# A change to a kernel

A Trainium2 kernel in Tile. Each change is traced through the code before it is run; then its result is given, and at the end why.

## The inputs

The reference program's inputs, by name, type and shape:

~~~text
x: float32 [16, 112, 256]
ctx_1024: float32 [16, 375, 256]
mask_BxS2_bf1: bool [16, 375]
mask_1x1xSxS2_ik1: int32 [1, 1, 112, 375]
g_xattn: float32 [4]
g_ffn: float32 [4]
L0_xattn_wq: float32 [256, 256]
L0_xattn_bq: float32 [256]
L0_xattn_wk: float32 [256, 256]
L0_xattn_bk: float32 [256]
L0_xattn_wv: float32 [256, 256]
L0_xattn_bv: float32 [256]
L0_xattn_ln_g: float32 [256]
L0_xattn_ln_b: float32 [256]
L0_xattn_kan_base_w: float32 [256, 256]
L0_xattn_kan_spline_w: float32 [256, 256, 8]
L0_xattn_kan_spline_scaler: float32 [256, 256]
L0_ffn_Wq: float32 [256, 256]
L0_ffn_routers: float32 [255, 256]
L0_ffn_leaf_keys: float32 [256, 256]
L0_ffn_leaf_values: float32 [256, 256]
L0_ffn_Wout_w: float32 [256, 256]
L0_ffn_Wout_b: float32 [256]
L1_xattn_Wq: float32 [1024, 256]
L1_xattn_Wkv: float32 [2048, 256]
L1_xattn_Wout: float32 [256, 1024]
L1_xattn_b_out: float32 [256]
L1_ffn_w1: float32 [8, 256, 128]
L1_ffn_b1: float32 [8, 128]
L1_ffn_w2: float32 [8, 128, 256]
L1_ffn_b2: float32 [8, 256]
L1_ffn_centroids: float32 [8, 256]
L1_ffn_w_route: float32 [8, 256]
L2_xattn_Wq: float32 [256, 256]
L2_xattn_bq: float32 [256]
L2_xattn_Wk: float32 [256, 256]
L2_xattn_bk: float32 [256]
L2_xattn_Wv: float32 [256, 256]
L2_xattn_bv: float32 [256]
L2_xattn_Wo: float32 [256, 256]
L2_xattn_bo: float32 [256]
L2_ffn_ln_w: float32 [256]
L2_ffn_Wg: float32 [256, 8]
L2_ffn_bg: float32 [8]
L2_ffn_W1a: float32 [8, 256, 1024]
L2_ffn_b1a: float32 [8, 1024]
L2_ffn_W1b: float32 [8, 256, 1024]
L2_ffn_b1b: float32 [8, 1024]
L2_ffn_W2: float32 [8, 1024, 256]
L2_ffn_b2: float32 [8, 256]
L3_xattn_Wq: float32 [256, 256]
L3_xattn_bq: float32 [256]
L3_xattn_Wk: float32 [256, 256]
L3_xattn_bk: float32 [256]
L3_xattn_Wv: float32 [256, 256]
L3_xattn_bv: float32 [256]
L3_xattn_Wo: float32 [256, 256]
L3_xattn_bo: float32 [256]
L3_ffn_w1: float32 [8, 704, 256]
L3_ffn_w2: float32 [8, 256, 704]
L3_ffn_w3: float32 [8, 704, 256]
L3_ffn_new_w1: float32 [1, 704, 256]
L3_ffn_new_w2: float32 [1, 256, 704]
L3_ffn_new_w3: float32 [1, 704, 256]
L3_ffn_gate_weight: float32 [8, 256]
L3_ffn_new_gate_weight: float32 [1, 256]
L3_ffn_gate_bias: float32 [1]
~~~

## The kernel

This version passes the check below. Parts that the changes do not touch are left out, as marked.

~~~python
from contextlib import ExitStack
import numpy as np
import concourse.bacc as bacc
import concourse.bass as bass
import concourse.tile as tile
from concourse import mybir
from concourse._compat import with_exitstack
from concourse.bass_utils import run_bass_kernel_spmd
from concourse.masks import make_identity, make_upper_triangular
F32 = mybir.dt.float32
U8 = mybir.dt.uint8
BF16 = mybir.dt.bfloat16
# ... lines 13 to 15 left out
AX = mybir.AxisListType
PSUM = bass.MemoryType.PSUM
P = 128
NB, S, KV, D = 16, 112, 375, 256
KC = 125
T = NB * S
NT = T // P
HT = NT // 2
GT = 4 * S
LN_EPS = 1e-5
MASKED = 2.0 ** 50
FMAX = 3.4028234663852886e38
# ... lines 28 to 31 left out
BK = 256
# ... lines 33 to 35 left out
_COLS = {}
def _col_layout():
    at = 0
# ... lines 39 to 43 left out
        _COLS[name] = (at, n)
        at += n
    return at
NCOL = _col_layout()
_ROWS = {}
def _row_layout():
    at = 0
# ... lines 51 to 54 left out
        _ROWS[name] = (at, n)
# ... lines 56 to 58 left out
C_M8, C_M9, C_KT, C_COS, C_SIN = 0, 64, 145, 520, 632
C_CEN = 744
NCON = 752
@with_exitstack
def flamingo_kernel(ctx, tc, a, out):
# ... lines 64 to 70 stand in the diff
    def wslot(name):
        return wpool.tile([P, 2048], F32, tag="w", name=name)
    def load_w(name, src=None):
        t = wslot(name)
        src = a[name] if src is None else src
        n = src.shape[1]
        nc.sync.dma_start(t[:, :n], src)
        return t
    def ps_pair(name):
        return psum.tile([P, 2, 512], F32, tag="s", name=name)
    def ps_pt(name):
        return psum.tile([P, 512], F32, tag="pt", name=name)
    def ps_o(name):
        return psum.tile([P, 512], F32, tag="o", name=name, bufs=1)
    def ps_mm(name):
        return psum.tile([P, 512], F32, tag="mm", name=name, bufs=1)
# ... lines 87 to 92 left out
    cols = const.tile([P, NCOL], F32, name="cols")
# ... lines 94 to 96 left out
    con = const.tile([P, NCON], F32, name="con")
# ... lines 98 to 100 left out
    hT = const.tile([P, 2, T], F32, name="hT")
    ident = const.tile([P, P], F32, name="ident")
    make_identity(nc, ident)
    ident_b = const.tile([P, P], BF16, name="ident_b")
    nc.vector.tensor_copy(ident_b, ident)
    def col(name, i=0):
        at, n = _COLS[name]
        return cols[:, at + i:at + i + 1]
    def cmat(name, k, n):
        at, _ = _COLS[name]
        return cols[:, at + k * n:at + (k + 1) * n]
# ... lines 112 to 117 stand in the diff
    nc.scalar.activation(gt, rows[:, g_at:g_at + 8], AF.Tanh)
    def g_x(i):
        return gt[:, i:i + 1]
    def g_f(i):
        return gt[:, 4 + i:5 + i]
    def inv_sqrt(pool, dst, src, eps, scale=1.0):
# ... lines 124 to 126 left out
    def to_hT(h, n0, n, scale_by=None):
# ... lines 128 to 138 left out
    def layernorm(pool, after=None, scale_by=None, keep=None):
        for half in range(2):
            n0 = half * HT
            st = pool.tile([P, HT, 6], F32, tag="st", name=f"st{half}", bufs=2)
# ... lines 143 to 162 left out
    def mm2(dst, lhs, rhs):
        for k in range(2):
            nc.tensor.matmul(dst, lhs(k), rhs(k), start=(k == 0), stop=(k == 1))
    def gated_add(pool, n, ps, g, bias):
        src = ps
        if bias is not None:
            t = pool.tile([P, D], F32, tag="oadd", name=f"oadd{n}", bufs=2)
            nc.vector.tensor_tensor(t, ps, bias, ALU.add)
            src = t
        nc.vector.scalar_tensor_tensor(x[:, n, :], src, g, x[:, n, :], ALU.mult, ALU.add)
    def context(pool, tag, b):
        cb = pool.tile([P, 2, KV], F32, tag="cb", name=f"{tag}cb{b}", bufs=2)
        nc.sync.dma_start(cb, cv[:, :, b * KV:(b + 1) * KV])
        return cb
# ... lines 177 to 193 left out
        mx = pool.tile([P, NT], F32, tag="gmx", name="gmx", bufs=1)
# ... lines 195 to 211 left out
        ps = ps_o(name)
# ... lines 213 to 215 left out
    def add_gated_biases(pool, gates, which):
        gT = pool.tile([8, T], F32, tag="gT", name="gT", bufs=1)
        for n0 in range(0, NT, 4):
            m = min(4, NT - n0)
            tp = ps_mm(f"gtp{n0}")
            for i in range(m):
                nc.tensor.transpose(tp[:8, i * P:(i + 1) * P], gates[:, n0 + i, :], ident)
            nc.scalar.copy(gT[:, n0 * P:(n0 + m) * P], tp[:8, :m * P])
        for n in range(NT):
            ps = ps_pt(f"gb{n}")
            nc.tensor.matmul(
                ps[:, :D], gT[:, n * P:(n + 1) * P], e_rows[:, which, :], start=True, stop=True
# ... lines 228 to 234 stand in the diff
        units = NB * nu
        def bank(t, name, n=1, bufs=1):
            shape = [P, 512] if n == 1 else [P, n, 512]
            return pp.tile(shape, F32, tag=t, name=f"{tag}{name}", bufs=bufs)
        made = {}
        def kv_tasks(w):
            b, un = divmod(w, nu)
            def k_part(c):
                if c == 0:
                    if un == 0:
                        made["cb", b] = context(pool, tag, b)
                    made["kT", w] = pool.tile(
                        [P, nc_, KV], F32, tag="kT", name=f"{tag}kT{w}", bufs=3
                    )
                ps = bank("mm", f"kps{w}_{c}", bufs=n_mm)
                mm2(ps[:, :KV], lambda k: wk(k, un * nc_ + c), lambda k: made["cb", b][:, k, :])
                k_out(made["kT", w][:, c, :], ps[:, :KV], c)
            def v_part(i):
                if i == 0:
                    made["v", w] = pool.tile([KC, 3, W], F32, tag="v", name=f"{tag}v{w}", bufs=3)
                ps = bank("mm", f"vps{w}_{i}", bufs=n_mm)
                mm2(ps[:KC, :W], lambda k: made["cb", b][:, k, i * KC:(i + 1) * KC],
                    lambda k: wv(k, un))
                if i == 1:
                    nc.scalar.copy(made["v", w][:, i, :], ps[:KC, :W])
                else:
                    nc.vector.tensor_copy(made["v", w][:, i, :], ps[:KC, :W])
            return [lambda c=c: k_part(c) for c in range(nc_)] + [
                lambda i=i: v_part(i) for i in range(3)]
        def q_tasks(G):
            n = qb * S
            def q_part(c):
                if c == 0:
                    made["qT", G] = pool.tile(
                        [P, nu * nc_, n], F32, tag="qT", name=f"{tag}qT{G}", bufs=2
                    )
                ps = bank("mm", f"qps{G}_{c}", bufs=n_mm)
                mm2(ps[:, :n], lambda k: wq(k, c), lambda k: hT[:, k, G * n:(G + 1) * n])
                q_out(made["qT", G][:, c, :], ps[:, :n], c, G)
            return [lambda c=c: q_part(c) for c in range(nu * nc_)]
# ... lines 275 to 291 left out
            mx = pool.tile([S, 2], F32, tag="mx", name=f"{tag}mx{w}_{p}", bufs=3)
            sums = pool.tile([S, 2], F32, tag="sums", name=f"{tag}sums{w}_{p}", bufs=3)
# ... lines 294 to 315 left out
        def by_keys(w, p):
            pe = made["pe", w, p]
            tp = bank("tp", f"tp{w}_{p}", 2)
            for j in range(2):
                for i in range(3):
                    nc.tensor.transpose(
                        tp[:KC, j, i * S:(i + 1) * S], pe[:, j, i * KC:(i + 1) * KC],
                        ident[:S, :S],
                    )
            pT = pool.tile([KC, 2, 3 * S], F32, tag="pT", name=f"{tag}pT{w}_{p}", bufs=3)
            made["pT", w, p] = pT
            if p % 2 == 0:
                nc.vector.tensor_copy(pT, tp[:KC, :, :3 * S])
            else:
                nc.scalar.copy(pT, tp[:KC, :, :3 * S])
        def values(w, p):
            if p == 0:
                made["po", w] = bank("po", f"po{w}")
            po, pT, v = made["po", w], made["pT", w, p], made["v", w]
            for i in range(3):
                for j in range(2):
                    c, p0 = where(p, j)
                    h = 2 * p + j
                    nc.tensor.matmul(
                        po[p0:p0 + hd, c * S:(c + 1) * S], v[:, i, h * hd:(h + 1) * hd],
                        pT[:, j, i * S:(i + 1) * S], start=i == 0, stop=i == 2,
                    )
            if p == 3:
                b, un = divmod(w, nu)
                late[:0] = unit_done(b, un, po, bank)
        late = []
# ... lines 347 to 349 left out
        for s in range(len(steps) + 3):
            if s < len(steps):
                w, p = steps[s]
                if p == 0:
                    if w % (nu * qb) == 0 and w + nu * qb < units:
                        late += q_tasks(w // (nu * qb) + 1)
                    if w + 1 < units:
                        late[:0] = kv_tasks(w + 1)
                scores(w, p)
            if late:
                late.pop(0)()
            if 2 <= s < len(steps) + 2:
# ... lines 362 to 570 stand in the diff
    make_upper_triangular(nc, tri_b, 1.0, diag=False)
    token_no = const.tile([P, NT], F32, name="token_no")
# ... lines 573 to 575 left out
    count = const.tile([P, P], F32, name="count")
# ... lines 577 to 584 left out
    dram = ctx.enter_context(tc.tile_pool(name="dram", bufs=1, space=bass.MemoryType.DRAM))
# ... lines 586 to 596 left out
        def small(shape, name, dt=F32, pool=pool):
# ... lines 598 to 647 left out
        one = small([P, NT, n_e], "one")
# ... lines 649 to 684 left out
        ps = ps_mm(f"{tag}slot")
# ... lines 686 to 697 left out
    def expert_blocks(pool, tag, n_e, weights, chunks, biased, ei, tok, gs, dst, scale_by=None):
# ... lines 699 to 766 left out
    def w3(t, at, n):
        return t[:, at:at + 2 * n].rearrange("p (k n) -> p k n", k=2)
    with tc.tile_pool(name="yT", bufs=1) as yTp:
        yT = yTp.tile([P, 2, T], F32, name="yT")
        wq, wk, wv, wbase = (w3(w_l0, i * 512, D) for i in range(4))
# ... lines 772 to 777 left out
        with tc.tile_pool(name="l0n", bufs=2) as pool:
            layernorm(pool)
        stage.close()
        with tc.tile_pool(name="l0x", bufs=2) as pool:
# ... lines 782 to 826 left out
            for b0 in range(0, NB, 4):
                for c in range(2):
                    tp = ps_pt(f"ytp{b0}_{c}")
                    for i in range(4):
                        nc.tensor.transpose(
                            tp[:, i * S:(i + 1) * S], y[:, b0 + i, c * P:(c + 1) * P], ident[:S, :S]
                        )
                    nc.vector.tensor_scalar(
                        yT[:, c, b0 * S:(b0 + 4) * S], tp[:, :GT], col("lng", c), col("lnb", c),
# ... lines 836 to 841 stand in the diff
                yb = yT[:, :, t0:t0 + 256]
                def add_terms(src, w, first, last):
                    for i in range(2):
                        for c in range(2):
                            nc.tensor.matmul(
                                acc[:, i, :D], src[:, c, i * P:(i + 1) * P], w(c),
# ... lines 848 to 852 left out
                for j in range(8):
# ... lines 854 to 866 left out
                    sp = pool.tile([P, 2, 256], F32, tag="sp", name=f"sp{t0}_{j}", bufs=3)
                    nc.vector.tensor_tensor(sp, s2, s1, ALU.subtract)
# ... lines 869 to 874 stand in the diff
        all3[n] = dram.tile([E3, *one], F32, name=f"all_{n}")
        for e in range(E3):
            tc.keep_in_program_order(
                nc.gpsimd.dma_start(all3[n][e], a[n][e] if e < 8 else a["new_" + n])
            )
    wq, wr, wl, wo = (w3(w_l0f, i * 512, D) for i in range(4))
    w_l1x = [load_w(n) for n in ("w_l1q", "w_l1k", "w_l1v", "w_l1o")]
    with tc.tile_pool(name="l0f", bufs=1) as pool:
        layernorm(pool)
        for half in range(2):
            qT = pool.tile([P, 2, HT * P], F32, tag="qT", name=f"fq{half}")
            gl = pool.tile([P, HT, 2 * P], F32, tag="gl", name=f"gl{half}")
            gr = pool.tile([P, HT, 2 * P], F32, tag="gr", name=f"gr{half}")
# ... lines 888 to 926 left out
            for s0 in range(0, HT * P, GT):
                for c in range(2):
                    ps = ps_mm(f"frp{half}_{s0}_{c}")
                    mm2(ps[:, :GT], lambda k: wl[:, k, c * P:(c + 1) * P],
                        lambda k: lT[:, k, s0:s0 + GT])
                    nc.vector.tensor_copy(rT[:, c, s0:s0 + GT], ps[:, :GT])
            for n in range(HT):
# ... lines 934 to 939 stand in the diff
    with tc.tile_pool(name="l1x", bufs=2) as pool, tc.tile_pool(
        name="a1ps", bufs=1, space=PSUM
    ) as pp:
        wq, wk, wv = (w.rearrange("p (k n) -> p k n", k=2) for w in w_l1x[:3])
        wo = w_l1x[3].rearrange("p (k n) -> p k n", k=8)
        def mask1(b):
            mu = pool.tile([S, KV], U8, tag="mu", name=f"mu{b}", bufs=2)
            nc.sync.dma_start(mu, a["mask1"][b].partition_broadcast(S))
            nm = pool.tile([S, KV], F32, tag="nm", name=f"nm{b}", bufs=2)
            nc.vector.tensor_scalar(nm, mu, -FMAX, FMAX, ALU.mult, ALU.add)
            return nm
        def q_out1(dst, ps, c, G):
            if c % 2:
                nc.scalar.activation(dst, ps, AF.Copy, scale=-0.125)
            else:
                nc.vector.tensor_scalar(dst, ps, -0.125, None, ALU.mult)
        def k_out1(dst, ps, c):
            if c % 2:
# ... lines 958 to 963 stand in the diff
            if b % 4 == 0 and un == 0:
                oT1[G] = pool.tile([P, 8, GT], F32, tag="oT", name=f"a1oT{G}", bufs=2)
            nc.scalar.copy(
                oT1[G][:, 4 * un:4 * un + 4, (b % 4) * S:(b % 4 + 1) * S],
                po[:, :4 * S].rearrange("p (c t) -> p c t", c=4),
            )
            def tile_of(n):
                ps = bank("mm", f"ops{n}", bufs=3)
                at = 0
                while at < P:
                    G_, c0 = divmod(n * P + at, GT)
                    m = min(P - at, GT - c0)
                    for k in range(8):
                        nc.tensor.matmul(
                            ps[at:at + m, :D], oT1[G_][:, k, c0:c0 + m], wo[:, k, :],
                            start=k == 0, stop=k == 7,
                        )
                    at += m
                gated_add(pool, n, ps[:, :D], g_x(1), row("bo1"))
            return [lambda n=n: tile_of(n) for n in range(NT)
                    if un == 1 and b * S < (n + 1) * P <= (b + 1) * S]
        attention8(
# ... lines 986 to 997 stand in the diff
            for n in range(HT):
                j_ = pool.tile([P, D], F32, tag="junk", name=f"junk{half}_{n}")
                at = half * HT + n
# ... lines 1001 to 1019 left out
        both = pool.tile([P, NT, 16], F32, name="both", bufs=1)
# ... lines 1021 to 1030 left out
        for e in range(E1):
            for t0, tn in BLOCKS:
# ... lines 1033 to 1035 left out
                nc.scalar.activation(hid[:, :tn], ps[:, :tn], AF.Gelu, bias=col("b1", e))
                for i in range(tn // P):
                    n = t0 // P + i
                    po = ps_pt(f"e1o{e}_{n}")
                    nc.tensor.matmul(
# ... lines 1041 to 1101 stand in the diff
                ss = pool.tile([P, HT], F32, tag="ss", name=f"ss{half}")
                for n in range(HT):
                    j_ = pool.tile([P, D], F32, tag="junk", name=f"junk2{half}_{n}")
# ... lines 1105 to 1119 left out
            two = pool.tile([P, NT, E2], F32, name="two", bufs=1)
            nc.vector.tensor_scalar(two, rk, 1.5, None, ALU.is_lt)
            gates = softmax_of(pool, lg, two, E2, g_f(2))
            ei, tok, gs = dispatch(pool, keep, "d2", rk, gates, E2)
# ... lines 1124 to 1129 stand in the diff
            ts = []
# ... lines 1131 to 1134 left out
            bias = biases.tile([P, 2, 1, 8], F32, tag="bias", name=f"bias2_{b}")
# ... lines 1136 to 1139 left out
        with tc.tile_pool(name="l2f", bufs=2) as pool:
# ... lines 1141 to 1143 left out
                store2, "lnw",
# ... lines 1145 to 1160 stand in the diff
        at = _COLS["bqP"][0]
        nc.vector.tensor_tensor(bqs, cols[:, at:at + 2], cols[:, at + 2:at + 4], ALU.add)
        m3i = pool.tile([S, KV], I32, name="m3i", bufs=1)
        nc.gpsimd.dma_start(m3i, a["mask3"])
        off = pool.tile([S, KV], F32, name="off", bufs=1)
        nc.vector.tensor_copy(off, m3i)
        least = pool.tile([S, 1], F32, name="least", bufs=1)
# ... lines 1168 to 1174 stand in the diff
            )
# ... lines 1176 to 1201 stand in the diff
            layernorm(pool, keep=hx)
# ... lines 1203 to 1216 left out
            two = pool.tile([P, NT, E3], F32, name="two", bufs=1)
# ... lines 1218 to 1233 left out
        with tc.tile_pool(name="l3f", bufs=2) as pool:
# ... lines 1235 to 1262 left out
    con = np.zeros((P, NCON), np.float32)
    for at, n in ((C_M8, 8), (C_M9, 9)):
# ... lines 1265 to 1269 left out
    cos, sin = np.cos(ang).astype(np.float32), np.sin(ang).astype(np.float32)
# ... lines 1271 to 1301 left out
    rot = _rotated()
    wq, wk = g["L2_xattn_Wq"].T, g["L2_xattn_Wk"].T
    bq, bk = g["L2_xattn_bq"], g["L2_xattn_bk"]
# ... lines 1305 to 1323 left out
    cols = {
        "bq0": _columns(g["L0_xattn_bq"]), "bk0": _columns(g["L0_xattn_bk"]),
        "lng": _columns(g["L0_xattn_ln_g"]), "lnb": _columns(g["L0_xattn_ln_b"]),
        "b1": _columns(g["L1_ffn_b1"]),
        "bqA": _columns(_in_slots(bq, bq)), "bqB": _columns(_in_slots(bq[rot], bq[rot])),
        "bkC": _columns(_in_slots(bk, bk[rot])),
# ... lines 1330 to 1349 left out
    arrays, args = {}, {}
    for name, v in _lay_out(inputs).items():
        arrays[f"in_{name}"] = v
        args[name] = nc.dram_tensor(
            f"in_{name}", v.shape, mybir.dt.from_np(v.dtype), kind="ExternalInput"
        ).ap()
# ... lines 1356 to 1360 left out
~~~

## The check

Each version is built for the chip and then run in the instruction-level simulator with its race detector on. The run must end, and the outputs must be finite and agree with the reference within bounds. A version can fail by a data race, a semaphore race, a deadlock, NaN or inf, wrong values, a read of memory that it has not written, or a refusal by the build. The simulator fills memory that was never written with NaN and refuses most reads of bytes that still belong to an earlier tile. Tile gives a tile its slot at its first write; tiles of one tag take their slots in the order in which the code first writes them, while other ready work may be reordered; a deadlock over slots is found when the kernel is built.

## Change 1, to the kernel above

~~~diff
--- before.py
+++ after.py
@@ -64,7 +64,7 @@
     nc = tc.nc
     const = ctx.enter_context(tc.tile_pool(name="const", bufs=1))
     wpool = ctx.enter_context(tc.tile_pool(name="wpool", bufs=6))
-    stage = ExitStack()
+    stage, kv_stage = ExitStack(), ExitStack()
     psum = None
     def banks(tag):
         return tc.tile_pool(name=f"{tag}ps", bufs=2, space=PSUM)
@@ -112,6 +112,15 @@
     def row(name, parts=P):
         at, n = _ROWS[name]
         return rows[:parts, at:at + n]
+    b2x = const.tile([P, 2, 2], F32, name="b2x")
+    qk_at = [_COLS[n][0] for n in ("bqA", "bkC")]
+    for h in range(8):
+        for i in range(2):
+            p0 = 32 * (h % 4)
+            nc.scalar.dma_start(
+                b2x[16 * h:16 * h + 16, i, :],
+                a["cols"][p0:p0 + 16, qk_at[i] + h // 4:qk_at[i] + 4:2],
+            )
     psum = stage.enter_context(banks("l0"))
     gt = const.tile([P, 8], F32, name="gt")
     g_at = _ROWS["gx"][0]
@@ -228,7 +237,7 @@
             )
             nc.vector.tensor_tensor(x[:, n, :], ps[:, :D], x[:, n, :], ALU.add)
     def attention8(pool, pp, tag, hd, nu, qb, wq, wk, wv, q_out, k_out, unit_done, n_sc, n_mm,
-                   mask_of=None):
+                   mask_of=None, beside=()):
         hc = P // hd
         nc_ = 8 // hc
         W = 8 * hd
@@ -362,209 +371,207 @@
                 by_keys(*steps[s - 2])
             if late:
                 late.pop(0)()
+            if s < len(beside):
+                beside[s]()
             if s >= 3:
                 values(*steps[s - 3])
             if late and (len(late) > 6 or s >= len(steps)):
                 late.pop(0)()
         for t in late:
             t()
-    ROUNDS = [(0, 3), (3, 6), (6, 8)]
-    def attention16(pool, pp, tag, q_out, k_done, wq, wk, wv, wo, bk, bv_at, bias, g,
-                    nm=None, maskT=None):
-        H = 8
-        units = 2 * NB
-        def bank(t, name, n=1):
-            shape = [P, 512] if n == 1 else [P, n, 512]
-            return pp.tile(shape, F32, tag=t, name=f"{tag}{name}")
+    def to_slots(dst, src):
+        for h in range(8):
+            p0 = 32 * (h % 4)
+            nc.sync.dma_start(dst[p0:p0 + 16, h // 4::2, :], src[16 * h:16 * h + 16, :, :])
+    half_on = [(r // 16) * 16 + (r + 8) % 16 for r in range(32)]
+    def rotary(pool, tag, dst, src, cos, sin, sign):
+        rot = pool.tile(list(src.shape), F32, tag="rot", name=f"rot{tag}", bufs=1)
+        nc.vector.stream_shuffle(rot, src, half_on)
+        nc.vector.scalar_tensor_tensor(rot, rot, sign, sin, ALU.mult, ALU.mult)
+        nc.vector.scalar_tensor_tensor(dst, src, sign, cos, ALU.mult, ALU.mult)
+        nc.vector.tensor_tensor(dst, dst, rot, ALU.add)
+    def kv_store(tag):
+        k = dram.tile([NB, P, 2, KV], F32, name=f"{tag}ks")
+        v = dram.tile([NB, KC, 3, 512], F32, name=f"{tag}vs")
+        return k, v
+    def keys_and_values(pool, tag, wk, wv, bk, store):
+        ks, vs = store
+        vts = [pool.tile([KC, 3, 16, 32], F32, name=f"{tag}v{i}", bufs=1) for i in range(2)]
+        for t in vts:
+            nc.gpsimd.memset(t, 1.0)
+        for b in range(NB):
+            cb = context(pool, tag, b)
+            kc = pool.tile([P, 2, KV], F32, tag="kc", name=f"{tag}kc{b}", bufs=2)
+            for c in range(2):
+                ps = ps_pt(f"{tag}kps{b}_{c}")
+                mm2(ps[:, :KV], lambda k: wk(k, c), lambda k: cb[:, k, :])
+                nc.scalar.activation(kc[:, c, :], ps[:, :KV], AF.Identity, bias=bk[:, c:c + 1])
+            nc.sync.dma_start(ks[b], kc)
+            vt = vts[b % 2]
+            for i0, n in ((0, 2), (2, 1)):
+                ps = ps_o(f"{tag}vps{b}_{i0}") if n == 2 else ps_mm(f"{tag}vps{b}_{i0}")
+                for i in range(n):
+                    mm2(ps[:KC, i * D:(i + 1) * D],
+                        lambda k: cb[:, k, (i0 + i) * KC:(i0 + i + 1) * KC], wv)
+                nc.scalar.copy(
+                    vt[:, i0:i0 + n, :, :16],
+                    ps[:KC, :n * D].rearrange("p (i h e) -> p i h e", i=n, h=16),
+                )
+            nc.sync.dma_start(vs[b], vt.rearrange("p i h e -> p i (h e)"))
+    def queries(pool, tag, wq, q_out):
+        qT = pool.tile([P, 4, T], F32, name=f"{tag}qT", bufs=1)
+        nc.gpsimd.memset(qT, 0.0)
+        def group(G):
+            qc = pool.tile([P, 2, GT], F32, tag="qc", name=f"{tag}qc{G}", bufs=4)
+            ps = ps_pair(f"{tag}qps{G}")
+            for c in range(2):
+                mm2(ps[:, c, :GT], lambda k: wq(k, c), lambda k: hT[:, k, G * GT:(G + 1) * GT])
+            rest = q_out(qc, ps, G)
+            def finish():
+                if rest is not None:
+                    rest()
+                to_slots(qT[:, :, G * GT:(G + 1) * GT], qc)
+            return finish
+        return qT, [group(G) for G in range(4)]
+    def attention16(pool, pp, tag, qT, finish_q, store, nm=None, maskT=None):
+        ks, vs = store
+        units = 4 * NB
+        oT = hT
         def fixed(shape, name, n, fill):
             ts = [pool.tile(shape, F32, name=f"{tag}{name}{i}", bufs=1) for i in range(n)]
             for t in ts:
                 nc.vector.memset(t, fill)
             return ts
         kTs = fixed([P, 4, KV], "kT", 3, 1.0)
-        qTs = fixed([P, 4, GT], "qT", 2, 0.0)
-        vs = fixed([KC, 3, 16, 32], "v", 3, 1.0)
-        mxs = fixed([S, H, 32], "mx", 2, 0.0)
+        mxs = fixed([S, 4, 32], "mx", 3, 0.0)
+        mi = pp.tile([P, 512], F32, name=f"{tag}mi", bufs=1)
+        M_MX, M_PO, M_OD, M_OT = 0, S, 2 * S, 2 * S + P
+        tiles = {}
+        def mm(*args, **kw):
+            tc.keep_in_program_order(nc.tensor.matmul(*args, **kw))
+        def tr(*args):
+            tc.keep_in_program_order(nc.tensor.transpose(*args))
+        def load(b):
+            to_slots(kTs[b % 3], ks[b])
+            tiles["v", b] = pool.tile([KC, 3, 512], F32, tag="v", name=f"{tag}v{b}", bufs=3)
+            nc.sync.dma_start(tiles["v", b], vs[b])
+        def cols_of(b):
+            return slice(b * S, (b + 1) * S)
+        def scores(u):
+            b, gr = divmod(u, 4)
+            kT, mx = kTs[b % 3], mxs[u % 3]
+            sc = pp.tile([P, 4, 512], F32, tag="sS", name=f"{tag}sc{u}", bufs=1)
+            for j in range(4):
+                p0 = 32 * j
+                mm(sc[:S, j, :KV], qT[p0:p0 + 32, gr, cols_of(b)], kT[p0:p0 + 32, gr, :],
+                   start=True, stop=True)
+            if nm is None:
+                nc.vector.tensor_reduce(mx[:, :, 16], sc[:S, :, :KV], AX.X, ALU.min)
+            else:
+                for j in range(4):
+                    ms = pool.tile([S, KV], F32, tag="ms", name=f"{tag}ms{u}_{j}", bufs=2)
+                    nc.vector.tensor_tensor_reduce(
+                        ms, sc[:S, j, :KV], nm, 1.0, FMAX, ALU.add, ALU.min, mx[:, j, 16:17]
+                    )
+        def maxima(u):
+            b, gr = divmod(u, 4)
+            tr(mi[:, M_MX:M_MX + S], mxs[u % 3].rearrange("p h r -> p (h r)"), ident[:S, :S])
+            qa = pool.tile([P, S], F32, tag="qa", name=f"{tag}qa{u}", bufs=3)
+            nc.vector.tensor_tensor(
+                qa, mi[:, M_MX:M_MX + S], qT[:, gr, cols_of(b)], ALU.subtract
+            )
+            tiles["qa", u] = qa
+        def slot(j, c):
+            at = (j - c) % 4 * S
+            return slice(at, at + S)
+        def by_keys(u):
+            b, gr = divmod(u, 4)
+            kT, qa = kTs[b % 3], tiles["qa", u]
+            st = pp.tile([P, 3, 512], F32, tag="sT", name=f"{tag}st{u}", bufs=1)
+            if maskT is not None:
+                for c in range(3):
+                    mm(st[:KC, c, :4 * S].rearrange("p (h t) -> p h t", h=4), ident_b[:KC, :KC],
+                       maskT[:, c * S:(c + 1) * S].unsqueeze(1).to_broadcast([KC, 4, S]),
+                       start=True, stop=False)
+            for t in range(4):
+                for c in range(3):
+                    j = (t + c) % 4
+                    p0 = 32 * j
+                    mm(st[:KC, c, slot(j, c)], kT[p0:p0 + 32, gr, c * KC:(c + 1) * KC],
+                       qa[p0:p0 + 32, :], start=maskT is None, stop=maskT is None or t == 3)
+            pT = pool.tile([KC, 3, 4 * S], F32, tag="pT", name=f"{tag}pT{u}", bufs=2)
+            nc.scalar.activation(pT, st[:KC, :, :4 * S], AF.Exp)
+            tiles["pT", u] = pT
+        def values(u):
+            b, gr = divmod(u, 4)
+            pT, v = tiles["pT", u], tiles["v", b]
+            for c in range(3):
+                for j in range(4):
+                    p0 = 32 * j
+                    h = 4 * gr + j
+                    mm(mi[p0:p0 + 32, M_PO:M_PO + S], v[:, c, 32 * h:32 * h + 32],
+                       pT[:, c, slot(j, c)], start=c == 0, stop=c == 2)
+            od = pool.tile([P, S], F32, tag="od", name=f"{tag}od{u}", bufs=2)
+            nc.scalar.copy(od, mi[:, M_PO:M_PO + S])
+            tiles["od", u] = od
+        def by_queries(u):
+            tr(mi[:S, M_OD:M_OD + P], tiles["od", u], ident)
+        def normalise(u):
+            p3 = mi[:S, M_OD:M_OD + P].rearrange("p (h r) -> p h r", h=4)
+            sums = pool.tile([S, 4], F32, tag="sums", name=f"{tag}sums{u}", bufs=2)
+            nc.vector.reciprocal(sums, p3[:, :, 16])
+            if u % 2 == 0:
+                tiles["o", u // 2] = pool.tile([S, P], F32, tag="o", name=f"{tag}o{u}", bufs=2)
+            o = tiles["o", u // 2][:, u % 2 * 64:u % 2 * 64 + 64]
+            nc.vector.tensor_tensor(
+                o.rearrange("p (h e) -> p h e", h=4), p3[:, :, :16],
+                sums.unsqueeze(2).to_broadcast([S, 4, 16]), ALU.mult,
+            )
+        def by_rows(w):
+            b, c = divmod(w, 2)
+            tr(mi[:, M_OT:M_OT + S], tiles["o", w], ident[:S, :S])
+            nc.scalar.copy(oT[:, c, cols_of(b)], mi[:, M_OT:M_OT + S])
+        finish_q[0]()
+        for b in range(2):
+            load(b)
+        for s in range(units + 6):
+            b = s // 4
+            if s % 4 == 0 and s < units:
+                if b + 2 < NB:
+                    load(b + 2)
+                if b % 4 == 1 and b < 13:
+                    finish_q[b // 4 + 1]()
+            if s < units:
+                scores(s)
+            if s >= 6 and s % 2 == 0:
+                by_rows(s // 2 - 3)
+            if 4 <= s < units + 4:
+                values(s - 4)
+            if 2 <= s < units + 2:
+                by_keys(s - 2)
+            if 4 <= s < units + 4:
+                by_queries(s - 4)
+            if 1 <= s < units + 1:
+                maxima(s - 1)
+            if 4 <= s < units + 4:
+                normalise(s - 4)
+    def outcome(pool, tag, wo, bv_at, bias, g):
         bvc = pool.tile([P, 2], F32, name=f"{tag}bvc", bufs=1)
         nc.sync.dma_start(bvc, a["rows"][bv_at:bv_at + D].rearrange("(c p) -> p c", p=P))
-        ps = bank("mm", "bias")
-        mm2(ps[:, :D], lambda k: bvc[:, k:k + 1].to_broadcast([P, P]), wo)
+        ps = ps_mm(f"{tag}bias")
+        mm2(ps[:, :D], lambda k: bvc[:, k:k + 1].to_broadcast([P, P]), lambda k: wo[:, k, :])
         brow = pool.tile([P, D], F32, name=f"{tag}brow", bufs=1)
         nc.vector.tensor_tensor(brow, ps[:, :D], row(bias), ALU.add)
-        def to_slots(dst, src):
-            for h in range(8):
-                p0 = 32 * (h % 4)
-                nc.sync.dma_start(dst[p0:p0 + 16, h // 4::2, :], src[16 * h:16 * h + 16, :, :])
-        def k_tasks(b):
-            held = {}
-            def k_part(c):
-                if c == 0:
-                    held["cb"] = context(pool, tag, b)
-                    held["kc"] = pool.tile([P, 2, KV], F32, tag="kc", name=f"{tag}kc{b}", bufs=1)
-                ps = bank("mm", f"kps{b}_{c}")
-                mm2(ps[:, :KV], lambda k: wk(k, c), lambda k: held["cb"][:, k, :])
-                nc.scalar.activation(
-                    held["kc"][:, c, :], ps[:, :KV], AF.Identity, bias=bk[:, c:c + 1]
-                )
-                if c == 1:
-                    to_slots(kTs[b % 3], k_done(b, held["kc"]))
-            def v_part(i):
-                ps = bank("mm", f"vps{b}_{i}")
-                mm2(ps[:KC, :D], lambda k: held["cb"][:, k, i * KC:(i + 1) * KC], wv)
-                nc.scalar.copy(
-                    vs[b % 3][:, i, :, :16], ps[:KC, :D].rearrange("p (h e) -> p h e", h=16)
-                )
-            return [lambda c=c: k_part(c) for c in range(2)] + [
-                lambda i=i: v_part(i) for i in range(3)]
-        def q_tasks(G):
-            qc = {}
-            def q_part(c):
-                if c == 0:
-                    qc[0] = pool.tile([P, 2, GT], F32, tag="qc", name=f"{tag}qc{G}", bufs=1)
-                ps = bank("mm", f"qps{G}_{c}")
-                mm2(ps[:, :GT], lambda k: wq(k, c), lambda k: hT[:, k, G * GT:(G + 1) * GT])
-                q_out(qc[0][:, c, :], ps[:, :GT], c, G)
-                if c == 1:
-                    to_slots(qTs[G % 2], qc[0])
-            return [lambda c=c: q_part(c) for c in range(2)]
-        oTs = {}
-        def o_tasks(b):
-            def tile_of(n):
-                ps = bank("mm", f"ops{n}")
-                t0 = n * P
-                at = 0
-                while at < P:
-                    G, c0 = divmod(t0 + at, GT)
-                    m = min(P - at, GT - c0)
-                    mm2(ps[at:at + m, :D], lambda k: oTs[G][:, k, c0:c0 + m], wo)
-                    at += m
-                gated_add(pool, n, ps[:, :D], g, brow)
-            return [lambda n=n: tile_of(n) for n in range(NT)
-                    if b * S < (n + 1) * P <= (b + 1) * S]
-        tiles = {}
-        def heads(u, r):
-            for j, hh in enumerate(range(*ROUNDS[r])):
-                gg, i = divmod(hh, 4)
-                yield j, hh, 2 * (u % 2) + gg, 32 * i
-        def scores(u, r):
-            b = u // 2
-            qs = slice((b % 4) * S, (b % 4 + 1) * S)
-            qT, kT, mx = qTs[(b // 4) % 2], kTs[b % 3], mxs[u % 2]
-            sc = bank("sS", f"sc{u}_{r}", 3)
-            h0, h1 = ROUNDS[r]
-            for j, hh, gr, p0 in heads(u, r):
-                nc.tensor.matmul(
-                    sc[:S, j, :KV], qT[p0:p0 + 32, gr, qs], kT[p0:p0 + 32, gr, :],
-                    start=True, stop=True,
-                )
-            if nm is None:
-                nc.vector.tensor_reduce(
-                    mx[:, h0:h1, 16], sc[:S, :h1 - h0, :KV], AX.X, ALU.min
-                )
-            else:
-                for j, hh, gr, p0 in heads(u, r):
-                    ms = pool.tile([S, KV], F32, tag="ms", name=f"{tag}ms{u}_{hh}", bufs=2)
-                    nc.vector.tensor_tensor_reduce(
-                        ms, sc[:S, j, :KV], nm, 1.0, FMAX, ALU.add, ALU.min, mx[:, hh, 16:17]
-                    )
-            if r == 2:
-                mf = mx.rearrange("p h r -> p (h r)")
-                for gg in range(2):
-                    nc.tensor.transpose(
-                        sc[:, 2, gg * S:(gg + 1) * S], mf[:, gg * P:(gg + 1) * P], ident[:S, :S]
-                    )
-                qa = pool.tile([P, 2, S], F32, tag="qa", name=f"{tag}qa{u}", bufs=2)
-                half = 2 * (u % 2)
-                nc.vector.tensor_tensor(
-                    qa, sc[:, 2, :2 * S].rearrange("p (g t) -> p g t", g=2),
-                    qT[:, half:half + 2, qs], ALU.subtract,
-                )
-                tiles["qa", u] = qa
-        def by_keys(u, r):
-            b = u // 2
-            kT, qa = kTs[b % 3], tiles["qa", u]
-            if r == 0:
-                tiles["pT", u] = pool.tile(
-                    [KC, H, 3 * S], F32, tag="pT", name=f"{tag}pT{u}", bufs=2
-                )
-            st = bank("sT", f"st{u}_{r}", 3)
-            h0, h1 = ROUNDS[r]
-            if maskT is not None:
-                for j, hh, gr, p0 in heads(u, r):
-                    nc.tensor.matmul(
-                        st[:KC, j, :3 * S], ident_b[:KC, :KC], maskT, start=True, stop=False
-                    )
-            for c in range(3):
-                for j, hh, gr, p0 in heads(u, r):
-                    nc.tensor.matmul(
-                        st[:KC, j, c * S:(c + 1) * S],
-                        kT[p0:p0 + 32, gr, c * KC:(c + 1) * KC], qa[p0:p0 + 32, gr % 2, :],
-                        start=maskT is None, stop=maskT is None or c == 2,
-                    )
-            nc.scalar.activation(
-                tiles["pT", u][:, h0:h1, :], st[:KC, :h1 - h0, :3 * S], AF.Exp
-            )
-        def values(u, r):
-            b = u // 2
-            if u % 2 == 0 and r == 0:
-                tiles["po", b] = bank("po", f"po{b}")
-            po, pT, v = tiles["po", b], tiles["pT", u], vs[b % 3]
-            for c in range(3):
-                for j, hh, gr, p0 in heads(u, r):
-                    nc.tensor.matmul(
-                        po[p0:p0 + 32, gr * S:(gr + 1) * S], v[:, c, 4 * gr + p0 // 32, :],
-                        pT[:, hh, c * S:(c + 1) * S], start=c == 0, stop=c == 2,
-                    )
-        def normalise(b):
-            po = tiles["po", b]
-            od = pool.tile([P, 4, S], F32, tag="od", name=f"{tag}od{b}", bufs=1)
-            nc.scalar.copy(od, po[:, :4 * S].rearrange("p (g t) -> p g t", g=4))
-            for gr in range(4):
-                nc.tensor.transpose(po[:S, gr * P:(gr + 1) * P], od[:, gr, :], ident)
-            p3 = po[:S, :].rearrange("p (h r) -> p h r", h=16)
-            sums = pool.tile([S, 16], F32, tag="sums", name=f"{tag}sums{b}", bufs=2)
-            nc.vector.reciprocal(sums, p3[:, :, 16])
-            o = pool.tile([S, D], F32, tag="o", name=f"{tag}o{b}", bufs=1)
-            nc.vector.tensor_tensor(
-                o.rearrange("p (h e) -> p h e", h=16), p3[:, :, :16],
-                sums.unsqueeze(2).to_broadcast([S, 16, 16]), ALU.mult,
-            )
-            for c in range(2):
-                nc.tensor.transpose(
-                    po[:, c * S:(c + 1) * S], o[:, c * P:(c + 1) * P], ident[:S, :S]
-                )
-            G = b // 4
-            if b % 4 == 0:
-                oTs[G] = pool.tile([P, 2, GT], F32, tag="oT", name=f"{tag}oT{G}", bufs=2)
-            nc.scalar.copy(
-                oTs[G][:, :, (b % 4) * S:(b % 4 + 1) * S],
-                po[:, :2 * S].rearrange("p (c t) -> p c t", c=2),
-            )
-        for t in k_tasks(0) + q_tasks(0):
-            t()
-        late = []
-        for u in range(units + 1):
-            if u % 2 == 0 and u < units:
-                b = u // 2
-                late += k_tasks(b + 1) if b + 1 < NB else []
-                late += q_tasks(b // 4 + 1) if b % 4 == 3 and b + 1 < NB else []
-            for r in range(3):
-                if u < units:
-                    scores(u, r)
-                if u > 0:
-                    by_keys(u - 1, r)
-                if u > 0 and r > 0:
-                    values(u - 1, r - 1)
-                for _ in range(2):
-                    if late:
-                        late.pop(0)()
-            if u > 0:
-                values(u - 1, 2)
-                if u % 2 == 0:
-                    normalise(u // 2 - 1)
-                    late = o_tasks(u // 2 - 1) + late
-        for t in late:
-            t()
+        for n0 in range(0, NT, 4):
+            m = min(4, NT - n0)
+            ps = ps_pair(f"{tag}ops{n0}").rearrange("p i (j d) -> p (i j) d", j=2)[:, :m, :]
+            for i in range(m):
+                mm2(ps[:, i, :], lambda k: hT[:, k, (n0 + i) * P:(n0 + i + 1) * P],
+                    lambda k: wo[:, k, :])
+            t = pool.tile([P, m, D], F32, tag="oadd", name=f"{tag}oadd{n0}", bufs=2)
+            nc.vector.tensor_tensor(t, ps, brow.unsqueeze(1).to_broadcast([P, m, D]), ALU.add)
+            xs = x[:, n0:n0 + m, :]
+            nc.vector.scalar_tensor_tensor(xs, t, g, xs, ALU.mult, ALU.add)
     ones_b = const.tile([P, P], BF16, name="ones_b")
     nc.vector.memset(ones_b, 1.0)
     tri_b = const.tile([P, P], BF16, name="tri_b")
@@ -836,6 +843,7 @@
                         ALU.mult, ALU.add,
                     )
         w_l0f = load_w("w_l0f")
+        kv_at = kv_stage.enter_context(tc.tile_pool(name="kv2", bufs=2, side="right"))
         with tc.tile_pool(name="kan", bufs=2) as pool:
             for t0 in range(0, T, 256):
                 acc = ps_pair(f"kan{t0}")
@@ -869,6 +877,20 @@
                     add_terms(sp, lambda c: w_sp[c][:, j * D:(j + 1) * D], False, j == 7)
                 for i in range(2):
                     gated_add(pool, t0 // P + i, acc[:, i, :D], g_x(0), None)
+    wkv = kv_at.tile([P, 1536], F32, name="wkv2", bufs=1)
+    nc.sync.dma_start(wkv, a["w_l2b"][:, :1536])
+    wks = kv_at.tile([P, 2, D], F32, name="wk2s", bufs=1)
+    nc.gpsimd.tensor_copy(
+        wks.rearrange("p k (h e) -> p k h e", h=16),
+        wkv[:, :1024].rearrange("p (k h r) -> p k h r", k=2, h=16)[:, :, :, :16],
+    )
+    wv2 = w3(wkv, 1024, D)
+    store_kv2 = kv_store("a2")
+    kr_store = dram.tile([NB, P, 2, KV], F32, name="krs")
+    keys_and_values(
+        kv_at, "k2", lambda k, c: wks[:, k, c * P:(c + 1) * P], lambda k: wv2[:, k, :],
+        b2x[:, 1, :], store_kv2,
+    )
     all3 = {}
     for n in ("w1", "w3", "w2"):
         one = a["new_" + n].shape
@@ -934,6 +956,7 @@
                 ps = ps_pt(f"fop{half}_{n}")
                 mm2(ps[:, :D], lambda k: rT[:, k, n * P:(n + 1) * P], lambda k: wo[:, k, :])
                 gated_add(pool, half * HT + n, ps[:, :D], g_f(0), row("bo0"))
+    kv_stage.close()
     with tc.tile_pool(name="l1n", bufs=2) as pool:
         layernorm(pool)
     stage.close()
@@ -958,6 +981,29 @@
                 nc.scalar.copy(dst, ps)
             else:
                 nc.vector.tensor_copy(dst, ps)
+        def key_rotations(pool):
+            tabs = pool.tile([P, 2, KV], F32, name="tabs", bufs=1)
+            for h in range(8):
+                for i in range(2):
+                    nc.scalar.dma_start(
+                        tabs[16 * h:16 * h + 16, i, :],
+                        a["con"][16 * i:16 * i + 16, C_KT:C_KT + KV],
+                    )
+            held = {}
+            def start(b, c):
+                held[b, c] = pool.tile([P, KV], F32, tag="kraw", name=f"kraw{b}_{c}", bufs=2)
+                nc.sync.dma_start(held[b, c], store_kv2[0][b, :, c, :])
+            def turn(b, c):
+                k = held[b, c]
+                rotary(pool, f"k{b}_{c}", k, k, tabs[:, 0, :], tabs[:, 1, :], 1.0)
+                nc.sync.dma_start(kr_store[b, :, c, :], k)
+            todo, halves = [], [(b, c) for b in range(NB) for c in range(2)]
+            start(*halves[0])
+            for i, h in enumerate(halves):
+                ahead = halves[i + 1:i + 2]
+                todo += [lambda ahead=ahead: [start(*n) for n in ahead], lambda: None,
+                         lambda h=h: turn(*h), lambda: None]
+            return todo
         oT1 = {}
         def unit_done1(b, un, po, bank):
             G = b // 4
@@ -986,12 +1032,13 @@
             pool, pp, "a1", 64, 2, 2, lambda k, c: wq[:, k, c * P:(c + 1) * P],
             lambda k, c: wk[:, k, c * P:(c + 1) * P],
             lambda k, un: wv[:, k, un * 512:(un + 1) * 512],
-            q_out1, k_out1, unit_done1, 1, 3, mask1,
+            q_out1, k_out1, unit_done1, 1, 3, mask1, key_rotations(pool),
         )
     psum = stage.enter_context(banks("l1f"))
     w1 = load_w("w_l1e1").rearrange("p (e k n) -> p e k n", e=E1, k=2)
     w2 = load_w("w_l1e2").rearrange("p (e n) -> p e n", e=E1)
-    w_l2x = [load_w(n) for n in ("w_l2a", "w_l2b")]
+    w_l2a = load_w("w_l2a")
+    w_l2o = load_w("w_l2o", a["w_l2b"][:, 1536:])
     with tc.tile_pool(name="l1f", bufs=2) as pool:
         hn = pool.tile([P, NT], F32, name="hn", bufs=1)
         def norms(h, half):
@@ -1041,61 +1088,39 @@
                         po[:, :D], hid[:, i * P:(i + 1) * P], w2[:, e, :], start=True, stop=True
                     )
                     gated_add(pool, n, po[:, :D], gates[:, n, e:e + 1], None)
-    wqA = w_l2x[0][:, :1024].rearrange("p (k h r) -> p k h r", k=2, h=16)
-    wkC = w_l2x[1][:, :1024].rearrange("p (k h r) -> p k h r", k=2, h=16)
-    wv, wo = (w3(w_l2x[1], 1024 + i * 512, D) for i in range(2))
-    with tc.tile_pool(name="l2n", bufs=2) as pool:
-        layernorm(pool)
-    stage.close()
-    with tc.tile_pool(name="l2x", bufs=2) as pool, tc.tile_pool(
-        name="a2ps", bufs=1, space=PSUM
-    ) as pp:
-        tabs = pool.tile([P, 2, KV], F32, name="tabs", bufs=1)
-        b2x = pool.tile([P, 2, 2], F32, name="b2x", bufs=1)
-        qk_at = [_COLS[n][0] for n in ("bqA", "bkC")]
-        for h in range(8):
-            for i in range(2):
-                nc.scalar.dma_start(
-                    tabs[16 * h:16 * h + 16, i, :], a["con"][16 * i:16 * i + 16, C_KT:C_KT + KV]
+    wqA = w_l2a[:, :1024].rearrange("p (k h r) -> p k h r", k=2, h=16)
+    wo = w3(w_l2o, 0, D)
+    with tc.tile_pool(name="l2x", bufs=2) as pool:
+        wqs = pool.tile([P, 2, D], F32, name="wq2s", bufs=1)
+        nc.vector.tensor_copy(
+            wqs.rearrange("p k (h e) -> p k h e", h=16), wqA[:, :, :, :16]
+        )
+        def q_out2(qc, ps, G):
+            for c in range(2):
+                nc.scalar.activation(
+                    qc[:, c, :], ps[:, c, :GT], AF.Identity, bias=b2x[:, 0, c:c + 1]
                 )
-                p0 = 32 * (h % 4)
-                nc.scalar.dma_start(
-                    b2x[16 * h:16 * h + 16, i, :],
-                    a["cols"][p0:p0 + 16, qk_at[i] + h // 4:qk_at[i] + 4:2],
-                )
-        wqs, wks = (pool.tile([P, 2, D], F32, name=n, bufs=1) for n in ("wq2s", "wk2s"))
-        for dst, src in ((wqs, wqA), (wks, wkC)):
-            nc.vector.tensor_copy(
-                dst.rearrange("p k (h e) -> p k h e", h=16), src[:, :, :, :16]
-            )
-        half_on = [(r // 16) * 16 + (r + 8) % 16 for r in range(32)]
-        def rotary(tag, dst, src, cos, sin, sign):
-            rot = pool.tile(list(src.shape), F32, tag="rot", name=f"rot{tag}", bufs=1)
-            nc.vector.stream_shuffle(rot, src, half_on)
-            nc.vector.scalar_tensor_tensor(rot, rot, sign, sin, ALU.mult, ALU.mult)
-            nc.vector.scalar_tensor_tensor(dst, src, sign, cos, ALU.mult, ALU.mult)
-            nc.vector.tensor_tensor(dst, dst, rot, ALU.add)
-        def q_out2(dst, ps, c, G):
-            qb = pool.tile([P, GT], F32, tag="qb", name=f"qb{G}_{c}", bufs=1)
-            nc.scalar.activation(qb, ps, AF.Identity, bias=b2x[:, 0, c:c + 1])
             cos, sin = (
-                con[:, at:at + S].unsqueeze(1).to_broadcast([P, 4, S]) for at in (C_COS, C_SIN)
-            )
-            four = [t.rearrange("p (b t) -> p b t", b=4) for t in (dst, qb)]
-            rotary(f"q{G}_{c}", *four, cos, sin, -1.0)
-        def k_done2(b, kc):
-            kr = pool.tile([P, 2, KV], F32, tag="kr", name=f"kr{b}", bufs=1)
-            for c in range(2):
-                rotary(f"k{b}_{c}", kr[:, c, :], kc[:, c, :], tabs[:, 0, :], tabs[:, 1, :], 1.0)
-            return kr
-        attention16(
-            pool, pp, "a2", q_out2, k_done2,
-            lambda k, c: wqs[:, k, c * P:(c + 1) * P],
-            lambda k, c: wks[:, k, c * P:(c + 1) * P],
-            lambda k: wv[:, k, :], lambda k: wo[:, k, :], b2x[:, 1, :],
-            _ROWS["bv2"][0], "bo2", g_x(2),
-        )
+                con[:, at:at + S].unsqueeze(1).to_broadcast([P, 4, S])
+                for at in (C_COS, C_SIN)
+            )
+            def rest():
+                for c in range(2):
+                    four = qc[:, c, :].rearrange("p (b t) -> p b t", b=4)
+                    rotary(pool, f"q{G}_{c}", four, four, cos, sin, -1.0)
+            return rest
+        with tc.tile_pool(name="l2n", bufs=2, side="right") as ln:
+            layernorm(ln)
+        qT, finish_q = queries(
+            pool, "a2", lambda k, c: wqs[:, k, c * P:(c + 1) * P], q_out2
+        )
+        stage.close()
+        with tc.tile_pool(name="a2ps", bufs=1, space=PSUM) as pp:
+            attention16(pool, pp, "a2", qT, finish_q, (kr_store, store_kv2[1]))
     psum = stage.enter_context(banks("l2f"))
+    with tc.tile_pool(name="l2o", bufs=2) as pool:
+        outcome(pool, "a2", wo, _ROWS["bv2"][0], "bo2", g_x(2))
+    kv_at = kv_stage.enter_context(tc.tile_pool(name="kv3", bufs=2, side="right"))
     with tc.tile_pool(name="l2k", bufs=1) as keep:
         with tc.tile_pool(name="l2r", bufs=2) as pool:
             def rms(h, half):
@@ -1124,6 +1149,14 @@
             add_gated_biases(pool, gates, 1)
             for n in range(NT):
                 nc.sync.dma_start(store2[1][n * P:(n + 1) * P, :], x[:, n, :])
+        wkv = kv_at.tile([P, 1024], F32, name="wkv3", bufs=1)
+        nc.sync.dma_start(wkv, a["w_l3"][:, 1024:])
+        wk3, wv3 = (w3(wkv, i * 512, D) for i in range(2))
+        store_kv3 = kv_store("a3")
+        keys_and_values(
+            kv_at, "k3", lambda k, c: wk3[:, k, c * P:(c + 1) * P], lambda k: wv3[:, k, :],
+            cols[:, _COLS["bk3"][0]:_COLS["bk3"][0] + 2], store_kv3,
+        )
         b_at = _COLS["b1a"][0]
         b_src = a["cols"][:, b_at:b_at + 128].rearrange("p (j e f) -> p j e f", j=2, e=E2)
         def weights2(e, b):
@@ -1145,16 +1178,10 @@
             )
         for n in range(NT):
             nc.sync.dma_start(x[:, n, :], store2[1][n * P:(n + 1) * P, :])
-    w_l3 = load_w("w_l3")
-    wq = w3(w_l3, 0, 512)
-    wk, wv = (w3(w_l3, 1024 + i * 512, D) for i in range(2))
+    kv_stage.close()
+    wq = w3(load_w("w_l3q", a["w_l3"][:, :1024]), 0, 512)
     wo = w3(load_w("w_l3o"), 0, D)
-    with tc.tile_pool(name="l3n", bufs=2) as pool:
-        layernorm(pool)
-    stage.close()
-    with tc.tile_pool(name="l3x", bufs=2) as pool, tc.tile_pool(
-        name="a3ps", bufs=1, space=PSUM
-    ) as pp:
+    with tc.tile_pool(name="l3x", bufs=2) as pool:
         wqs = pool.tile([P, 2, D], F32, name="wqs", bufs=1)
         nc.vector.tensor_tensor(wqs, wq[:, :, :D], wq[:, :, D:], ALU.add)
         bqs = pool.tile([P, 2], F32, name="bqs", bufs=1)
@@ -1168,7 +1195,7 @@
         nc.vector.tensor_reduce(least, off, AX.X, ALU.min)
         nc.vector.tensor_scalar(off, off, least, None, ALU.is_gt)
         maskT = pool.tile([KC, 3 * S], BF16, name="maskT", bufs=1)
-        ps = pp.tile([P, 512], F32, tag="mm", name="m3ps")
+        ps = ps_o("m3ps")
         for c in range(3):
             nc.tensor.transpose(
                 ps[:KC, c * S:(c + 1) * S], off[:, c * KC:(c + 1) * KC], ident[:S, :S]
@@ -1176,26 +1203,31 @@
         nc.vector.tensor_scalar(maskT, ps[:KC, :3 * S], -MASKED, None, ALU.mult)
         nc.vector.tensor_scalar(off, off, MASKED, None, ALU.mult)
         nc.vector.tensor_scalar(least, least, 0.0, None, ALU.is_equal)
-        ps = pp.tile([P, 512], F32, tag="mm", name="z3ps")
+        ps = ps_mm("z3ps")
         nc.tensor.matmul(
             ps[:, :S], least.to_broadcast([S, P]), ident[:S, :S], start=True, stop=True
         )
         some = pool.tile([P, S], F32, name="some", bufs=1)
         nc.vector.tensor_scalar(some, ps[:, :S], -0.25, None, ALU.mult)
-        def q_out3(dst, ps, c, G):
-            nc.vector.scalar_tensor_tensor(
-                dst.rearrange("p (b t) -> p b t", b=4), ps.rearrange("p (b t) -> p b t", b=4),
-                bqs[:, c:c + 1], some.unsqueeze(1).to_broadcast([P, 4, S]), ALU.add, ALU.mult,
-            )
-        bk = cols[:, _COLS["bk3"][0]:_COLS["bk3"][0] + 2]
-        attention16(
-            pool, pp, "a3", q_out3, lambda b, kc: kc,
-            lambda k, c: wqs[:, k, c * P:(c + 1) * P],
-            lambda k, c: wk[:, k, c * P:(c + 1) * P],
-            lambda k: wv[:, k, :], lambda k: wo[:, k, :], bk,
-            _ROWS["bv3"][0], "bo3", g_x(3), off, maskT,
-        )
+        def q_out3(qc, ps, G):
+            for c in range(2):
+                nc.vector.scalar_tensor_tensor(
+                    qc[:, c, :].rearrange("p (b t) -> p b t", b=4),
+                    ps[:, c, :GT].rearrange("p (b t) -> p b t", b=4),
+                    bqs[:, c:c + 1], some.unsqueeze(1).to_broadcast([P, 4, S]),
+                    ALU.add, ALU.mult,
+                )
+        with tc.tile_pool(name="l3n", bufs=2, side="right") as ln:
+            layernorm(ln)
+        qT, finish_q = queries(
+            pool, "a3", lambda k, c: wqs[:, k, c * P:(c + 1) * P], q_out3
+        )
+        stage.close()
+        with tc.tile_pool(name="a3ps", bufs=1, space=PSUM) as pp:
+            attention16(pool, pp, "a3", qT, finish_q, store_kv3, off, maskT)
     psum = stage.enter_context(banks("l3f"))
+    with tc.tile_pool(name="l3o", bufs=2) as pool:
+        outcome(pool, "a3", wo, _ROWS["bv3"][0], "bo3", g_x(3))
     with tc.tile_pool(name="l3k", bufs=1) as keep:
         with tc.tile_pool(name="l3r", bufs=2) as pool:
             hx = pool.tile([P, NT, D], F32, name="hx", bufs=1)
~~~

### Trace

**Step 1. Hunks in order.**
- Head: `kv_stage` is a second ExitStack. `b2x` becomes a const tile, filled by 16 DMAs.
- `attention8`: a list `beside`, one entry per step.
- Block of attention16: new `to_slots`, `rotary`, `kv_store`, `keys_and_values`, `queries`, `outcome`. `attention16` is rewritten with 64 units, PSUM tags `sS` (4 banks), `sT` (3) and `mi` (1), three fixed `kTs`, three `mxs`, tag `v` with 3 slots, and `oT = hT`.
- kan: right-side pool `kv2`; layer 2 keys and values go to DRAM `a2ks`, `a2vs`, and `krs` is declared.
- l0f end: `kv_stage.close()`.
- l1x: `key_rotations`, from `store_kv2[0]` to `kr_store`.
- l1f: `w_l2a` and `w_l2o` are loaded.
- l2x, l2o, kv3, l3x, l3o: callers of the new functions.

**Step 2. `b2x` and `to_slots`.**
Do the loops cover `b2x`? Eight values of h times 16 rows give partitions 0 to 127 for both i, so every byte is written before `b2x[:, 1, :]` is read.
In `to_slots`, row 16h of chunk c is head 8c+h. Its group (8c+h)//4 = 2c + h//4 is what `h//4::2` selects, and its row is 32*(h % 4). The mapping is right.

**Step 3. `beside` and the key rotations.**
Steps in attention8: 16 batches, 2 units, 4 pairs = 128. `todo` holds 32 halves times 4 = 128 entries, and the loop runs 131 trips, so all are called.
Tag `kraw` has 2 slots. Trip 0 starts half 1, trip 2 turns half 0, trip 4 starts half 2 in half 0's slot after its `nc.sync.dma_start(kr_store[b, :, c, :], k)`. Two slots are enough. Every half of `krs` is written before layer 2 loads it.

**Step 4. `keys_and_values`.**
`ps_o` receives 2 × 256 = 512 columns, exactly one bank. Each `mm2` finishes its pair before the next `start`, so no open group is cleared. `vts` is filled with 1.0, and columns 0 to 15 of each head are overwritten, so column 16 carries the row sum. The GpSimd copy has SBUF on both sides, which is legal.

**Step 5. `queries` and `oT = hT`.**
Could `by_rows` overwrite `hT` before a query matmul reads it? `[group(G) for G in range(4)]` issues all four groups' matmuls before attention16 is called, and `finish` does not touch `hT`. Tag `qc` has 4 slots for 4 tiles. This closes on that list.

**Step 6. PSUM in attention16.**
4 + 3 + 1 = 8 banks, with `stage.close()` before. `mi` columns run to 2*112 + 128 + 112 = 464 of 512.
In `values`, does one `start` clear another open group? The four heads occupy four quadrants, and the Trainium skill's PSUM page says clearing is per bank and quadrant. The order c = 0, 1, 2 runs under `mm` with no transpose between, so the sums survive.

In `by_keys`, different row tiles write one bank, which that page warns about. Order without mask: (j0,c0), (j1,c1), (j2,c2), (j1,c0), (j2,c1), (j3,c2), (j2,c0), (j3,c1), (j0,c2), and so on. The fourth writes bank 0 after the first; it shares row group 1 with the second, which ends after the first because matmuls finish in order. The sixth comes after the fifth, which shares row group 2 with the third, the previous writer of bank 2. The stagger holds through the last, (j1,c2). The mask matmul opens each bank, and the heads add to it.

**Step 7. `mxs`, `o` and the last trips.**
`scores(s)` writes `mxs[s % 3]` and `maxima(s - 1)` reads one step behind; no overlap. At s=6 `by_rows(0)` follows `normalise(0)` and `normalise(1)` at s=4, 5. The last trip is s=69, and s=68 gives `by_rows(31)`. Complete.

**Step 8. Lifetime of `kTs`.**
Writer: `to_slots(kTs[b % 3], ks[b])` in `load`. Readers: `scores(u)` and `by_keys(u)` through `kTs[b % 3]` with b = u // 4. Does the two-ahead load fit in three buffers?
- Before the loop: batch 0 into `kTs[0]`, batch 1 into `kTs[1]`.
- s=0: `load(2)` writes `kTs[2]`, which is free.
- s=4: b=1, and `load(b + 2)` is `load(3)`, into `kTs[0]`. It stands at the head of the trip. Later in the same trip comes `by_keys(s - 2)` = `by_keys(2)`: batch 0, group 2, reading `kTs[0]`. At s=5 `by_keys(3)` reads it too.

These tiles are single fixed tiles, so no slot protects the old contents. Dependencies follow the order of the code: the DMA waits for `by_keys(1)`, and `by_keys(2)` waits for the DMA. It therefore reads batch 3's keys on every schedule.
- Middle, s=28: b=7, `load(9)` writes `kTs[0]`; `by_keys(26)` and `by_keys(27)` are batch 6, also `kTs[0]`.
- Last, s=52: `load(15)` writes `kTs[0]`, which batch 12 still needs for `by_keys(50)` and `by_keys(51)`.

So in batches 0 to 12, groups 2 and 3 (heads 8 to 15) form their exponentials from the keys three batches later, while their maximum in `qa` comes from the right keys. Nothing is unordered, so no race is reported.

**Step 9. Is the result finite, and does it reach an output?**
`normalise` divides by column 16, the sum of the same wrong exponentials, so the row stays a finite average of the right values with wrong weights. An exponent could exceed 0, but fp32 overflow needs a score about 88 above the maximum of the right keys, which is unlikely. `outcome` adds it to `x` through `g_x(2)` and `g_x(3)`, in two layers.

**Step 10. Tag `v`, the same prefetch.**
`v3` takes `v0`'s slot at its first write, while `values(0..3)` at s=4 to 7 still read `v0`. Here the slot makes the DMA wait for the release after `values(3)`. Is that a cycle? `values(3)` needs `by_keys(3)`, hence the `kTs[0]` DMA, issued ahead of the `v3` DMA on the sync queue. `finish_q[1]` behind it is needed only at `scores(16)`. It stalls but does not lock.

**Step 11. `outcome` and pool sides.**
`ps_pair` seen as 4 × 256 holds m ≤ 4 token tiles, the last trip m=2. `kv2`, `kv3` and the `ln` pools lie on the right, each closed before the next opens there. Space totals cannot be formed from the printed lines.

**Step 12. Weighing.**
One certain fault: `load(b + 2)` overwrites `kTs[(b - 1) % 3]` before the last two `by_keys` of batch b-1. It is ordered and finite, and the build has no reason to object. The expected result is wrong values; the remaining doubt is whether the bounds are loose enough to hide it, or an unseen space limit.

Verdict before the run: it gives wrong values (chance of passing: 5 in 100).

### Result

The version failed with a data race.

~~~text
PsumBankConflict: PSUM bank conflict (core 0): PE WRITE(a2st0_11087) and the earlier PE WRITE(a2st0_11087) both use PSUM bank 5, partitions 0-31, and nothing orders them: the earlier instruction is PE instruction #4564 and engine PE is only synchronized with PE instructions through #4559. PSUM collision: two Tensor Engine matmuls from different row tiles (stationary operands at SBUF partitions 0 and 32, tiling mode 32x128) write the same PSUM bank quadrant (partitions 0-124 and 0-124) without ordering. The PE array runs different row tiles of one tiling mode concurrently; on trn2 this is NRT error 1004 (PSUM_COLLISION) at 4 or more fp32 columns per matmul and silently wrong sums at 1-2 columns.
Prior Instruction I-11088 :  PE Matmult wait:S[DVE_49]>=2219 out=[dt.float32@a2st0_11087_set:[[1536, 125], [1, 112]]] in=[dt.float32@a2qa0_11079_set:[[112, 32], [1, 112]], dt.float32@a2kT0_11005_set:[[1500, 32], [1, 125]]] start_tensor_calc=True stop_tensor_calc=True tile_size=(32, 128) tile_position=(0, 0) 
Current Instruction I-11091 :  PE Matmult out=[dt.float32@a2st0_11087_set+112:[[1536, 125], [1, 112]]] in=[dt.float32@a2qa0_11079_set+3584:[[112, 32], [1, 112]], dt.float32@a2kT0_11005_set+48000:[[1500, 32], [1, 125]]] start_tensor_calc=True stop_tensor_calc=True tile_size=(32, 128) tile_position=(32, 0) 
~~~

## Trying a fix

The prior write I-11088, PE #4564, is (j0,c0): tile_position (0, 0), offset 0 of a2st0. The current one, I-11091, is (j1,c0): tile_position (32, 0), offset +112, the same bank 5. PE is ordered only through #4559. The `(t + c) % 4` stagger of the rewritten `by_keys` puts four row tiles into each chunk's bank; queue order through a shared row group, as step 6 argued, is no ordering here. Here each bank is given one row tile until its `Exp` has read it. Four heads by bank need nine banks in all, so one-bank tiles per head over three slots are used, the fourth waiting for a release. `values` follows the new layout. Separately, step 8's early `load(b + 2)` overwrites `kTs`; loading `b + 1` from batch 1 on mends it.

~~~diff
--- before.py
+++ after.py
@@ -482,24 +482,17 @@
             )
             tiles["qa", u] = qa
-        def slot(j, c):
-            at = (j - c) % 4 * S
-            return slice(at, at + S)
         def by_keys(u):
             b, gr = divmod(u, 4)
             kT, qa = kTs[b % 3], tiles["qa", u]
-            st = pp.tile([P, 3, 512], F32, tag="sT", name=f"{tag}st{u}", bufs=1)
-            if maskT is not None:
+            pT = pool.tile([KC, 4, 3 * S], F32, tag="pT", name=f"{tag}pT{u}", bufs=2)
+            for j in range(4):
+                p0 = 32 * j
+                st = pp.tile([P, 512], F32, tag="sT", name=f"{tag}st{u}_{j}", bufs=3)
+                if maskT is not None:
+                    mm(st[:KC, :3 * S], ident_b[:KC, :KC], maskT, start=True, stop=False)
                 for c in range(3):
-                    mm(st[:KC, c, :4 * S].rearrange("p (h t) -> p h t", h=4), ident_b[:KC, :KC],
-                       maskT[:, c * S:(c + 1) * S].unsqueeze(1).to_broadcast([KC, 4, S]),
-                       start=True, stop=False)
-            for t in range(4):
-                for c in range(3):
-                    j = (t + c) % 4
-                    p0 = 32 * j
-                    mm(st[:KC, c, slot(j, c)], kT[p0:p0 + 32, gr, c * KC:(c + 1) * KC],
-                       qa[p0:p0 + 32, :], start=maskT is None, stop=maskT is None or t == 3)
-            pT = pool.tile([KC, 3, 4 * S], F32, tag="pT", name=f"{tag}pT{u}", bufs=2)
-            nc.scalar.activation(pT, st[:KC, :, :4 * S], AF.Exp)
+                    mm(st[:KC, c * S:(c + 1) * S], kT[p0:p0 + 32, gr, c * KC:(c + 1) * KC],
+                       qa[p0:p0 + 32, :], start=maskT is None, stop=maskT is None or c == 2)
+                nc.scalar.activation(pT[:, j, :], st[:KC, :3 * S], AF.Exp)
             tiles["pT", u] = pT
         def values(u):
@@ -511,5 +504,5 @@
                     h = 4 * gr + j
                     mm(mi[p0:p0 + 32, M_PO:M_PO + S], v[:, c, 32 * h:32 * h + 32],
-                       pT[:, c, slot(j, c)], start=c == 0, stop=c == 2)
+                       pT[:, j, c * S:(c + 1) * S], start=c == 0, stop=c == 2)
             od = pool.tile([P, S], F32, tag="od", name=f"{tag}od{u}", bufs=2)
             nc.scalar.copy(od, mi[:, M_PO:M_PO + S])
@@ -538,6 +531,6 @@
             b = s // 4
             if s % 4 == 0 and s < units:
-                if b + 2 < NB:
-                    load(b + 2)
+                if 1 <= b < NB - 1:
+                    load(b + 1)
                 if b % 4 == 1 and b < 13:
                     finish_q[b // 4 + 1]()
~~~

Each `sT` bank now holds one head, and the next head in it waits for the `Exp`, which waited for the matmuls. The PSUM count stays 4 + 3 + 1 = 8, and `pT` keeps its size. Batch b + 1 is loaded at trip 4b, after the last readers of batch b - 2 at trips 4b - 3 and 4b - 1. The open risk is another fault behind the first, in `mi` or later layers. Passing is likelier than not. Chance of passing: 77 in 100.

The patched version passed the check.

The run confirms that the patched build passes the check; the patched version was not run on a chip. The patch cures the race: one head per `sT` bank, with a release between heads. With the mask of layer 3, the bank also takes the mask matmul, whose operand covers 125 partitions, so "one row tile" per bank in the try holds only among the 32-row tiles; the message speaks of row tiles of one tiling mode. It gives up the single `Exp` per unit, now four, and the load two batches ahead, now one. No run tested the `load(b + 1)` hunk alone, nor showed wrong values from the early load.

## Why change 1 failed

The rule that decides the case is stated by the message and by the Trainium skill's PSUM page: different row tiles of one tiling mode must not write one bank and quadrant at once, and software must synchronize them. `mm` fixes program order through `tc.keep_in_program_order`, which the checker does not take as ordering.

The removed `by_keys` was protected by `st[:KC, j, c * S:(c + 1) * S]`: one bank per head in a round, and the next round's tile waited for the `Exp`.

On a chip the outcome is unclear: the message names error 1004 when such writes collide, but the tensor engine page reports matmuls starting and ending in program order, and no page measures this stagger.

The trace in hindsight. Step 6 went wrong. It found the sharing and the page's warning, then closed it with "it shares row group 1 with the second, which ends after the first because matmuls finish in order". That assumes that (j1,c1) passes on an order against (j0,c0), though the two are different row tiles and no semaphore stands between them. The cited page asks for synchronization by software, and `mm` shows only program order. Setting `c` as bank beside `p0 = 32 * j` as row tile shows the clash at the first unit.

Step 8 recounts correctly: `load(3)` at s=4 overwrites `kTs[0]` before `by_keys(2)` and `by_keys(3)`. It is a real second fault by the code, but no run showed it, because the race in `a2st0` came first. The patched version lacks it: `load(3)` now stands at s=8, behind `by_keys(3)` at s=5. Step 12 called this later fault the one certain fault and expected wrong values.

To carry over. When a change regroups small-K matmuls, list for each PSUM bank and quadrant the row tiles of one tiling mode (operand start partitions) that write it; if there is more than one, look for a synchronization between them, and do not accept program order or a stagger as one.
